# A change to a kernel

A Trainium2 kernel in raw Bass. Each change is traced through the code before it is run; then its result is given, and at the end why.

## The inputs

The reference program's inputs, by name, type and shape:

~~~text
x: float32 [8, 256, 128]
ctx_1024: float32 [8, 256, 128]
L0_attn_W_qkv: float32 [384, 128]
L0_attn_b_qkv: float32 [384]
L0_attn_W_out: float32 [128, 128]
L0_attn_b_out: float32 [128]
L0_xattn_Wq: float32 [128, 128]
L0_xattn_bq: float32 [128]
L0_xattn_Wk: float32 [128, 128]
L0_xattn_bk: float32 [128]
L0_xattn_Wv: float32 [128, 128]
L0_xattn_bv: float32 [128]
L0_ffn_scores: float32 [512, 8]
L0_ffn_expert_weights: float32 [512, 2]
L0_ffn_top_experts: int32 [512, 2]
L0_ffn_w1: float32 [128, 1024]
L0_ffn_w2: float32 [1024, 128]
L1_attn_W_qkv: float32 [384, 128]
L1_attn_b_qkv: float32 [384]
L1_xattn_Wq: float32 [128, 128]
L1_xattn_bq: float32 [128]
L1_xattn_Wk: float32 [128, 128]
L1_xattn_bk: float32 [128]
L1_xattn_Wv: float32 [128, 128]
L1_xattn_bv: float32 [128]
L1_xattn_Wo: float32 [128, 128]
L1_xattn_bo: float32 [128]
L1_ffn_routing_token: float32 [128]
L1_ffn_gamma_l: float32 [128]
L1_ffn_w1_l: float32 [64, 128]
L1_ffn_b1_l: float32 [64]
L1_ffn_w2_l: float32 [128, 64]
L1_ffn_b2_l: float32 [128]
L1_ffn_gamma_h: float32 [128]
L1_ffn_w1_h: float32 [512, 128]
L1_ffn_b1_h: float32 [512]
L1_ffn_w2_h: float32 [128, 512]
L1_ffn_b2_h: float32 [128]
~~~

## The kernel

This version passes the check below. Parts that the changes do not touch are left out, as marked.

~~~python
import concourse.bass as bass
from concourse import mybir
from contextlib import ExitStack
import numpy as np
fp32 = mybir.dt.float32
bf16 = mybir.dt.bfloat16
int32 = mybir.dt.int32
ALU = mybir.AluOpType
ACT = mybir.ActivationFunctionType
AX = mybir.AxisListType
B, S, D = 8, 256, 128
P = 128
NT = S // P
H, DH = 16, 8
# ... lines 15 to 20 stand in the diff
NG = H // G
EPS = 1e-5
L = 4
# ... lines 24 to 36 left out
FIRST = (0, B)
UP_AT = (2, 5, 8, 12, 14)
AHEAD = 2
AHEAD_C = 3
SELF = (0, 2)
def build(nc, t):
    ctx = ExitStack()
    with ctx:
        def sb(name, shape, dt=fp32):
            return ctx.enter_context(nc.sbuf_tensor(name + "_sb", shape, dt))
        def ps(name, shape, dt=fp32):
            return ctx.enter_context(nc.psum_tensor(name, shape, dt))
        def sem(name):
            return ctx.enter_context(nc.semaphore(name))
        x_all = sb("x_all", [P, B * NT, D])
        ctxT = sb("ctxT", [P, B * S])
        ident = sb("ident", [P, P])
        ident_bf = sb("ident_bf", [P, P], bf16)
# ... lines 55 to 61 stand in the diff
        rstd = sb("rstd", [P, 2, NT])
        xn = sb("xn", [P, 2, NT, D])
        xnT = sb("xnT", [P, 2, S])
        qkf = sb("qkf", [P, 2, 2, S])
        rest = sb("rest", [P, 2, S])
        parts = sb("parts", [P, 2, 2, 3, S], bf16)
        stack = sb("stack", [P, 3, 2, HP, S], bf16)
        def max_rows(s3, a):
            return stack[MAXROW::ROWS, s3, a]
        v_aug = sb("v_aug", [P, 4, NT, H, 32])
# ... lines 72 to 79 stand in the diff
        v_ctx = sb("v_ctx", [P, B, NT, D])
        v_one = sb("v_one", [P, 2, NT, D])
# ... lines 82 to 118 left out
        def row():
            first = next(rows_free)
# ... lines 121 to 141 left out
        s1_ps = [ps(f"s1_ps{i}", [P, NT, S]) for i in range(3)]
        s2_ps = [ps(f"s2_ps{i}", [P, NT, S]) for i in range(2)]
# ... lines 144 to 150 stand in the diff
        kv_psum, kv_copied, v_ctx_ready = sem("kv_psum"), sem("kv_copied"), sem("v_ctx_ready")
        ones_ready, stack_clear = sem("ones_ready"), sem("stack_clear")
        filled = [sem(f"filled{i}") for i in range(3)]
        v_aug_ready, pool_const = sem("v_aug_ready"), sem("pool_const")
        stats_ready, mv_ready, rstd_step, rstd_ready, xn_ready = (
            sem("stats_ready"), sem("mv_ready"), sem("rstd_step"), sem("rstd_ready"), sem("xn_ready"))
# ... lines 157 to 162 stand in the diff
        s2_psum, exp_ready, pv_psum, uT_ready = sem("s2_psum"), sem("exp_ready"), sem("pv_psum"), sem("uT_ready")
        u_psum, inv_ready, o_ready = sem("u_psum"), sem("inv_ready"), sem("o_ready")
        oT_psum, oT_ready, y_psum = sem("oT_psum"), sem("oT_ready"), sem("y_psum")
        biased, x_ready = sem("biased"), sem("x_ready")
        causal_step = sem("causal_step")
        sc_psum, mask_step, negmax1_ready, bias_ready, prob_ready = (
            sem("sc_psum"), sem("mask_step"), sem("negmax1_ready"), sem("bias_ready"), sem("prob_ready"))
        probT_psum, probT_ready, o1_psum, inv1_ready, x_mid = (
            sem("probT_psum"), sem("probT_ready"), sem("o1_psum"), sem("inv1_ready"), sem("x_mid"))
# ... lines 172 to 177 left out
        xr_ready, xrT_psum, xrT_ready, light_bias = sem("xr_ready"), sem("xrT_psum"), sem("xrT_ready"), sem("light_bias")
# ... lines 179 to 188 left out
        def has(n, lo):
            return lo <= n < lo + B
# ... lines 191 to 196 left out
        def v_count(n):
            return n + 1 if n < B else max(B, n + 1 - B)
        def in_middle(n):
            return B + AHEAD <= n < 3 * B + AHEAD_C
# ... lines 201 to 203 left out
        def at(lo, first, second):
            return second if lo else first
        def steps_of(lo):
            return range(-3, B) if lo == 0 else range(B - 1, 2 * B + 2)
        def item(m):
            return m if m < B else m + 2 * B
        def batch(n):
            return n % B if n < 2 * B else (n + FT // NT) % B
        def tiles(n):
            return slice(NT * batch(n), NT * batch(n) + NT)
        def last_tiles(b):
            return tiles(3 * B + b)
        def many(n):
            return n if n < B else n - 2 * B
# ... lines 218 to 223 stand in the diff
            return s1_ps[b % 2][:, 0, :].rearrange("p (t d) -> p t d", d=D)
        def light_bank(b):
# ... lines 226 to 231 stand in the diff
            eng.wait_ge(rest_ready, 2 * n + 2)
            eng.tensor_tensor(parts[:, u, :, 2, :], rest[:, :, :], parts[:, u, :, 1, :], ALU.subtract).then_inc(parts_ready, 1)
            eng.wait_ge(parts_ready, n + 1)
        @block.sync
        def _(sp):
            def load_x(c):
                tiles = slice(4 * c, 4 * c + 4)
# ... lines 239 to 245 stand in the diff
                sp.dma_start(max_rows(s3, 1), one_rows[:, :].unsqueeze(1).broadcast_to([2, HP, S])).then_inc(filled[s3], 16)
            sp.wait_ge(ones_ready, 1)
            fill_stack(0)
            load_x(1)
            sp.dma_start(w_att[:, 1:2, :, :], t["w_att"][1:2].rearrange("l w p d -> p l w d")).then_inc(w_cross_in, 16)
            def load_ctx(part):
                half = slice(part * B * S // 2, (part + 1) * B * S // 2)
                sp.dma_start(ctxT[:, half], t["ctxT"][:, half]).then_inc(ctx_in[part], 16)
# ... lines 254 to 274 left out
            def load_stack(n):
                u, s3 = n % 2, n % 3
# ... lines 277 to 295 left out
        def _(pool):
# ... lines 297 to 307 left out
            def clear_stack(s3):
                pool.memset(stack[:, s3].rearrange("p a h n -> p (a h n)").bitcast(fp32), 0.0).then_inc(stack_clear, 1)
            clear_stack(0)
            def rstd_step_(n):
                u = n % 2
                pool.wait_ge(mv_ready, NT * (n + 1))
                pool.tensor_scalar(rstd[:, u, :], mv[:, u, :, 1], EPS, None, ALU.add).then_inc(rstd_step, 1)
                pool.wait_ge(rstd_step, n + 1)
                pool.tensor_tensor(rstd[:, u, :], rstd[:, u, :], minus_half[:, 0:NT], ALU.pow).then_inc(rstd_ready, 1)
# ... lines 317 to 324 stand in the diff
            def v_ctx_bias(b):
                pool.wait_ge(kv_copied, 2 * b + 2)
                pool.tensor_tensor(v_ctx[:, b], v_ctx[:, b], b_vo[:, 1, 0:1, :].broadcast_to([P, NT, D]), ALU.add).then_inc(v_ctx_ready, 1)
            def z_norms(b):
# ... lines 329 to 332 left out
                pool.tensor_scalar(rs, var, EPS, None, ALU.add).then_inc(rn_step, 1)
# ... lines 334 to 377 left out
        def _(act):
# ... lines 379 to 384 left out
            def xnT_copy(n):
                bank = pv_ps[0] if in_middle(n) else prep_ps
                act.wait_ge(xnT_psum, n + 1)
                if n >= 2:
                    if (n - 2) // B == 1:
                        act.wait_ge(qk_psum, n - 1)
                    else:
                        act.wait_ge(v_psum, v_count(n - 2))
                act.activation(xnT[:, n % 2, :], bank[:, 0, :], ACT.Copy).then_inc(xnT_ready, 1)
            def qk_copy(n):
                act.wait_ge(qk_psum, n + 1)
                if n >= 2:
                    if B <= n - 2 < 3 * B:
                        act.wait_ge(sc_psum, n - 2 - B + 1)
                    else:
                        act.wait_ge(parts_ready, many(n - 2) + 1)
                if n == 0:
# ... lines 402 to 427 stand in the diff
            def hidden(q, f):
                c = NC * q + f
# ... lines 430 to 432 left out
                act.activation(d_hT[:, q % 2, f, :], up_bank(c), ACT.Gelu, bias=d_b1[:, f:f + 1]).then_inc(d_h_ready, 1)
            def oT_copy(n):
                act.wait_ge(oT_psum, n + 1)
                if n >= 2:
                    act.wait_ge(y_psum, n - 1)
                act.activation(oT[:, n % 2, :], out_ps[:, 0:S], ACT.Copy).then_inc(oT_ready, 1)
            def softmax_exps(n):
# ... lines 440 to 443 left out
                for k in range(NT):
                    w = P if n >= 2 * B and k == 0 else S
                    act.activation(prob[:, r % 2, k, 0:w], s1_ps[r % 2][:, k, 0:w], ACT.Exp, bias=negbias[:, r % 2, k:k + 1],
                                   scale=D ** -0.5, accum_out=den[:, r % 2, k:k + 1]).then_inc(prob_ready, 1)
# ... lines 448 to 463 left out
            for lo in MANY:
                if lo == B:
                    for i in range(B, 3 * B + 1):
                        expert = i == FFN_STEP
                        if expert:
# ... lines 469 to 475 left out
                            for n in ahead(i, 2):
                                xnT_copy(n)
                            expert_gelus(6, NF)
                        else:
# ... lines 480 to 486 stand in the diff
                                softmax_exps(i)
                            for n in ahead(i, 2):
                                xnT_copy(n)
                            if i == B:
                                oT_copy(B - 1)
                ups = 0
                kv_done = 0 if lo == 0 else B
                for i in steps_of(lo):
                    x = prepared(i, lo)
                    for h in range(H):
                        if has(i, lo):
                            exps(i, h)
                        if i == 2 * B and h in UP_AT:
                            if ups == 0:
                                act.wait_ge(d_in, 96)
# ... lines 502 to 528 stand in the diff
                act.wait_ge(shifted_ready, j + 1)
                act.activation(e_row[:, :], shifted[:, :], ACT.Exp).then_inc(e_ready, 1)
            def branch_copies(q):
                for b in (2 * q, 2 * q + 1):
                    act.wait_ge(d_y_psum, 2 * b + 1)
                    act.activation(heavy[:, NT * b:NT * b + NT, :], heavy_bank(b), ACT.Copy).then_inc(heavy_copied, 1)
                    act.wait_ge(d_y_psum, 2 * b + 2)
                    act.activation(x_all[:, last_tiles(b), :], light_bank(b), ACT.Copy).then_inc(light_done, 1)
# ... lines 537 to 549 left out
        def _(dve):
# ... lines 551 to 573 left out
            def ln_apply(n):
                u = n % 2
                dve.wait_ge(rstd_ready, n + 1)
                if n >= 2:
                    dve.wait_ge(xnT_psum, n - 1)
                for k in range(NT):
                    i = dve.tensor_scalar(xn[:, u, k, :], x_all[:, tiles(n).start + k, :], mv[:, u, k, 0:1], rstd[:, u, k:k + 1],
# ... lines 581 to 626 stand in the diff
                x2 = x_all[:, tiles(item(n)), :]
                dve.tensor_tensor(x2, out_ps[:, 0:S].rearrange("p (t d) -> p t d", d=D), x2, ALU.add).then_inc(x_ready, 1)
            def v_copy_one(n):
                r = n - B
                dve.wait_ge(v_psum, v_count(n))
                if r >= 2:
                    dve.wait_ge(o1_psum, r - 1)
                bank = pv_ps[1] if in_middle(n) else prep_ps
# ... lines 635 to 657 left out
            def residual_one(n):
                r, first = n - B, tiles(n).start
# ... lines 660 to 717 left out
            def fold_gamma():
                dve.wait_ge(d_in, 96)
                dve.tensor_scalar(d_w1[:, 0:NC - 1, :], d_w1[:, 0:NC - 1, :], gamma[:, 0:1], D ** 0.5, ALU.mult, ALU.mult).then_inc(d_folded, 1)
                dve.tensor_scalar(d_w1[:, NC - 1, :], d_w1[:, NC - 1, :], gamma[:, 1:2], D ** 0.5, ALU.mult, ALU.mult).then_inc(d_folded, 1)
                dve.memset(ones[:, :], 1.0).then_inc(s_row_ready, 1)
                dve.memset(k_inv[:, :], 1.0 / KEFF).then_inc(s_row_ready, 1)
                dve.memset(level[:, 0:1], S / KEFF * float(np.exp(LEVEL0))).then_inc(chain, 1)
            for lo in MANY:
                if lo == B:
# ... lines 727 to 737 stand in the diff
                            residual_one(i - 1)
                        if 0 < i - FFN_STEP <= FT:
                            f_residual(i - FFN_STEP - 1)
                        for n in ahead(i, 1):
# ... lines 742 to 749 stand in the diff
                            residual(B - 1)
                        if i == B + 3:
# ... lines 752 to 754 left out
                for i in steps_of(lo):
                    x = prepared(i, lo)
                    for h in range(H):
                        ln = x if lo else i + 3
                        if h == at(lo, 0, 1) and ln is not None:
                            ln_stats(ln)
                        if has(i + 1, lo):
                            row_max(i + 1, h)
                        if h == 2 and ln is not None:
# ... lines 764 to 778 stand in the diff
                            if h == 3:
                                z_norm_stats(i - 2 - B)
# ... lines 781 to 785 left out
            dve.tensor_copy(s_row[:, :], pv_ps[0][0:B, 0, :]).then_inc(s_row_ready, 1)
# ... lines 787 to 874 left out
        def _(pe):
            pe.wait_ge(pool_const, 4)
            def xn_transpose(n):
                u = n % 2
                bank = pv_ps[0] if in_middle(n) else prep_ps
                pe.wait_ge(xn_ready, n + 1)
                for k in range(NT):
                    i = pe.transpose(bank[:, 0, k * P:(k + 1) * P], xn[:, u, k, :], ident[:, :])
                i.then_inc(xnT_psum, 1)
            def qk_project(n):
                u, l = n % 2, n // B
                pe.wait_ge(xnT_ready, n + 1)
                if n == 0:
                    pe.wait_ge(w_in, 48)
                i = pe.matmul(prep_ps[:, 0, :], w_att[:, l, 0, :], xnT[:, u, :], start=True, stop=True)
                if l == 1:
                    i.then_inc(qk_psum, 1)
                    return
                pe.matmul(prep_ps[:, 1, :], w_att[:, l, 1, :], xnT[:, u, :] if l in SELF else ctxT[:, S * batch(n):S * batch(n) + S],
                          start=True, stop=True).then_inc(qk_psum, 1)
            def kv_project(b):
# ... lines 896 to 901 left out
                first = S * b
                pe.matmul(s2_ps[b % 2][:, 0, :], w_att[:, 1, 1, :], ctxT[:, first:first + S], start=True, stop=True)
                for k in range(NT):
                    i = pe.matmul(s2_ps[b % 2][:, 1, k * D:(k + 1) * D], ctxT[:, first + k * P:first + (k + 1) * P], w_att[:, 1, 2, :],
                                  start=True, stop=True)
                i.then_inc(kv_psum, 1)
            def v_project(n):
                u, l = n % 2, n // B
                bank = pv_ps[1] if in_middle(n) else prep_ps
                for k in range(NT):
# ... lines 912 to 971 stand in the diff
            def xr_transpose(b):
                pe.wait_ge(xr_ready, b + 1)
                for k in range(NT):
                    i = pe.transpose(prep_ps[:, 0, k * P:(k + 1) * P], xr[:, b % 2, k, :], ident[:, :])
                i.then_inc(xrT_psum, 1)
            def out_project(n):
                pe.wait_ge(oT_ready, n + 1)
                for k in range(NT):
                    i = pe.matmul(out_ps[:, k * D:(k + 1) * D], oT[:, n % 2, k * P:(k + 1) * P], w_att[:, item(n) // B, 3, :],
                                  start=True, stop=True)
                i.then_inc(y_psum, 1)
# ... lines 983 to 1002 left out
            def prob_transpose(n):
# ... lines 1004 to 1007 left out
                bank = s2_ps[r % 2][:, :, :].rearrange("p t q -> p (t q)")
# ... lines 1009 to 1050 left out
            for lo in MANY:
                if lo == B:
                    for i in range(B, 3 * B + 1):
                        if i == B:
                            weighted_sum(B - 1, 3)
# ... lines 1056 to 1062 stand in the diff
                        if expert:
                            expert_transpose()
# ... lines 1065 to 1071 stand in the diff
                        for n in ahead(i, 1):
                            pe.wait_ge(qk_ready, 2 * n)
                            qk_project(n)
                        if expert:
                            expert_up(4)
# ... lines 1077 to 1087 stand in the diff
                            expert_up(7)
                        if 0 < i - FFN_STEP <= FT:
# ... lines 1090 to 1092 left out
                        for n in ahead(i, 1):
                            if n >= 2 * B:
                                pe.wait_ge(v_ready, v_count(n - 1))
# ... lines 1096 to 1104 left out
                    pe.wait_ge(v_ready, v_count(3 * B + AHEAD_C - 1))
                ups = 0
                prep_free = (qk_ready, 2 * (3 * B + AHEAD_C)) if lo else None
                kv_done = 0 if lo == 0 else B
                for i in steps_of(lo):
                    x = prepared(i, lo)
                    if i == B:
# ... lines 1112 to 1127 stand in the diff
                                pe.wait_ge(xrT_ready, 2)
# ... lines 1129 to 1183 stand in the diff
                    i = pe.transpose(pv_ps[1][:, 0, k * B:(k + 1) * B], weight[:, k * P:(k + 1) * P], ident[0:B, 0:B])
                i.then_inc(w_psum, 1)
            def down(q):
                pe.wait_ge(xrT_ready, B)
# ... lines 1188 to 1211 left out
            pe.wait_ge(xrT_ready, B - 1)
            xr_transpose(B - 1)
            for q in range(5):
                if 1 <= q < 4:
                    pe.wait_ge(xrT_ready, 2 * q + 2)
                    up(q)
                if q >= 1:
                    down(q - 1)
def laid_out(i):
# ... lines 1221 to 1240 stand in the diff
    out["f_w2"] = i["L0_ffn_w2"].reshape(NF, P, D).transpose(1, 0, 2)
    out["f_ew"] = i["L0_ffn_expert_weights"].reshape(FT, P, 2).transpose(1, 0, 2)
    out["d_w1"] = np.concatenate([i["L1_ffn_w1_h"].T, pad(i["L1_ffn_w1_l"].T, 1)], 1).reshape(D, NC, P)
    out["d_w2"] = np.concatenate([i["L1_ffn_w2_h"].T, pad(i["L1_ffn_w2_l"].T, 0)], 0).reshape(NC, P, D).transpose(1, 0, 2)
    out["d_b1"] = np.concatenate([i["L1_ffn_b1_h"], pad(i["L1_ffn_b1_l"], 0)]).reshape(NC, P).T
    out["d_b2"] = np.stack([i["L1_ffn_b2_h"], i["L1_ffn_b2_l"]])
    out["gamma"] = np.stack([i["L1_ffn_gamma_h"], i["L1_ffn_gamma_l"]], -1)
# ... lines 1248 to 1259 left out
~~~

## The check

Each version is built for the chip and then run in the instruction-level simulator with its race detector on. The run must end, and the outputs must be finite and agree with the reference within bounds. A version can fail by a data race, a semaphore race, a deadlock, NaN or inf, wrong values, a read of memory that it has not written, or a refusal by the build. The simulator fills memory that was never written with NaN and refuses most reads of bytes that still belong to an earlier tile. The race detector takes semaphore waits and drains, with what follows from them, as order. Queue order serves between TensorE's matmuls and transposes, except in the row-tile case below; on another engine it does not order a compute instruction's write after an earlier compute instruction's read, whatever the distance. It also counts as data races, when nothing orders them, two engines on one PSUM bank and 32-partition quadrant, reads included; two matmuls from different row tiles of one tiling mode into one bank and quadrant; and two Pool instructions in which different Q7 cores both read or both write the same 16 partitions, the cores being counted from each operand's start partition. A wait on an engine's compute instruction covers its earlier compute instructions. Most reads of SBUF or PSUM bytes last written under another tensor's name are refused, padding included.

## Change 1, to the kernel above

~~~diff
--- before.py
+++ after.py
@@ -15,6 +15,7 @@
 HP = H // 2
 ROWS = P // 2
 MAXROW = ROWS - 2
+UW = DH + 1
 TERMS = ((0, 0), (0, 1), (0, 2), (1, 0), (1, 1), (2, 0))
 STACKED = 16 * 2 * len(TERMS)
 G = 4
@@ -55,7 +56,8 @@
         minus_half = sb("minus_half", [P, FT])
         one_rows = sb("one_rows", [2, S], bf16)
         w_att = sb("w_att", [P, L, 4, D])
-        b_qk = sb("b_qk", [P, L, 2])
+        b_qkv = sb("b_qkv", [P, L, 3])
+        bv_cols = sb("bv_cols", [P, 2, P])
         b_vo = sb("b_vo", [P, L, 2, D])
         stats = sb("stats", [P, 2, NT, 6])
         mv = sb("mv", [P, 2, NT, 2])
@@ -72,8 +74,8 @@
         negmax = sb("negmax", [P, 2, NT, H], bf16)
         maxrow = sb("maxrow", [DH, 2, 2, S], bf16)
         probT = sb("probT", [P, 8, NT, S])
-        uT = sb("uT", [P, 2, NG, S])
-        den_inv = sb("den_inv", [P, NT, H])
+        uT = sb("uT", [P, 2, 2, S])
+        den_inv = sb("den_inv", [P, H, 2])
         o_tok = sb("o_tok", [P, 2, NT, D])
         oT = sb("oT", [P, 2, S])
         k_ctx = sb("k_ctx", [P, B * S])
@@ -144,7 +146,7 @@
         pv_ps = [ps("pv_ps", [P, 2, S]), s1_ps[2]]
         prep_ps = ps("prep_ps", [P, 2, S])
         out_ps = ps("out_ps", [P, 512])
-        prep_bf = prep_ps[:, :, :].bitcast(bf16)
+        maxT_bank = (out_ps[:, S:2 * S].bitcast(bf16)[0:DH, 0:S], prep_ps[:, 1, :].bitcast(bf16)[0:DH, 0:S])
         x_in = [sem(f"x_in{i}") for i in range(4)]
         w_in, w_cross_in, w_rest_in = sem("w_in"), sem("w_cross_in"), sem("w_rest_in")
         ctx_in = [sem(f"ctx_in{i}") for i in range(2)]
@@ -157,6 +159,7 @@
         xnT_psum, xnT_ready, qk_psum, qk_ready = sem("xnT_psum"), sem("xnT_ready"), sem("qk_psum"), sem("qk_ready")
         part1_ready, rest_ready, parts_ready = sem("part1_ready"), sem("rest_ready"), sem("parts_ready")
         v_psum, v_ready = sem("v_psum"), sem("v_ready")
+        bv_ready, fold_psum, bias_folded = sem("bv_ready"), sem("fold_psum"), sem("bias_folded")
         stacked = [sem(f"stacked{i}") for i in range(3)]
         s1_psum, max_ready, maxT_psum, maxT_ready = sem("s1_psum"), sem("max_ready"), sem("maxT_psum"), sem("maxT_ready")
         max_in = [[sem(f"max_in{i}{hf}") for hf in range(2)] for i in range(3)]
@@ -218,6 +221,8 @@
         out_ps2 = out_ps[:, :].rearrange("p (t q) -> p t q", q=S)
         def max_column(h):
             return h // 8 * 8 + h % 2 * 4 + h // 2 % 4
+        def max_head(h):
+            return h ^ 1
         def up_bank(c):
             return (s1_ps if c < NC else s2_ps)[c % 2][:, :, :].rearrange("p t q -> p (t q)")
         def heavy_bank(b):
@@ -226,6 +231,12 @@
             return (prep_ps, out_ps2)[b % 2][:, 0, :].rearrange("p (t d) -> p t d", d=D)
         def split(eng, m):
             n, u = m, m % 2
+            eng.wait_ge(qk_ready, 2 * item(m) + 2)
+            if m >= 1:
+                eng.wait_ge(parts_ready, m)
+            if m >= 2:
+                eng.wait_ge(stacked[(m - 2) % 3], STACKED * ((m - 2) // 3 + 1))
+            eng.tensor_copy(parts[:, u, :, 0, :], qkf[:, u]).then_inc(part1_ready, 1)
             eng.wait_ge(part1_ready, n + 1)
             eng.tensor_tensor(rest[:, :, :], qkf[:, u], parts[:, u, :, 0, :], ALU.subtract).then_inc(rest_ready, 1)
             eng.tensor_tensor(parts[:, u, :, 1, :], qkf[:, u], parts[:, u, :, 0, :], ALU.subtract).then_inc(rest_ready, 1)
@@ -239,7 +250,7 @@
                 sp.dma_start(x_all[:, tiles, :], t["x"].rearrange("b (t p) d -> p (b t) d", p=P)[:, tiles, :]).then_inc(x_in[c], 16)
             load_x(0)
             sp.dma_start(w_att[:, 0:1, :, :], t["w_att"][0:1].rearrange("l w p d -> p l w d")).then_inc(w_in, 16)
-            sp.dma_start(b_qk[:, :, :], t["b_qk"]).then_inc(w_in, 16)
+            sp.dma_start(b_qkv[:, :, :], t["b_qkv"]).then_inc(w_in, 16)
             sp.dma_start(b_vo[:, :, :, :].rearrange("p l w d -> p (l w d)"), t["b_vo"].rearrange("l w d -> (l w d)").partition_broadcast(P)).then_inc(w_in, 16)
             def fill_stack(s3):
                 sp.wait_ge(stack_clear, s3 + 1)
@@ -317,8 +328,7 @@
             def add_bias(m):
                 n = item(m)
                 l = n // B
-                if m == 0:
-                    pool.wait_ge(w_in, 48)
+                pool.wait_ge(bias_folded, 1 if l == 0 else 2)
                 pool.wait_ge(xn_ready, n + 1)
                 x2 = x_all[:, tiles(n), :]
                 pool.tensor_tensor(x2, x2, b_vo[:, l, 1:2, :].broadcast_to([P, NT, D]), ALU.add).then_inc(biased, 1)
@@ -402,26 +412,40 @@
                     act.wait_ge(w_in, 48)
                 for a in range(1 if n // B == 1 else 2):
                     act.activation(qkf[:, n % 2, a, :], prep_ps[:, a, :], ACT.Identity,
-                                   bias=b_qk[:, n // B, a:a + 1]).then_inc(qk_ready, 2 if n // B == 1 else 1)
+                                   bias=b_qkv[:, n // B, a:a + 1]).then_inc(qk_ready, 2 if n // B == 1 else 1)
             def kv_copy(b):
                 act.wait_ge(kv_psum, b + 1)
                 act.activation(k_ctx[:, S * b:S * b + S], s2_ps[b % 2][:, 0, :], ACT.Identity,
-                               bias=b_qk[:, 1, 1:2]).then_inc(kv_copied, 1)
+                               bias=b_qkv[:, 1, 1:2]).then_inc(kv_copied, 1)
                 act.activation(v_ctx[:, b].rearrange("p t d -> p (t d)"), s2_ps[b % 2][:, 1, :], ACT.Copy).then_inc(kv_copied, 1)
             def max_copy(n, hf):
                 act.wait_ge(maxT_psum, 2 * n + hf + 1)
                 if n >= 2:
                     act.wait_ge(max_in[(n - 2) % 3][hf], 16 * ((n - 2) // 3 + 1))
-                act.activation(maxrow[:, n % 2, hf, :], prep_bf[0:8, 0, 0:S], ACT.Copy).then_inc(maxT_ready, 1)
+                act.activation(maxrow[:, n % 2, hf, :], maxT_bank[hf], ACT.Copy).then_inc(maxT_ready, 1)
             def place_max(n, hf):
                 u, s3 = n % 2, n % 3
                 act.wait_ge(maxT_ready, 2 * n + hf + 1)
                 act.dma_start(max_rows(s3, 0)[:, HP // 2 * hf:HP // 2 * (hf + 1), :], maxrow[:, u, hf, :]).then_inc(max_in[s3][hf], 16)
-            def u_copy(n, gb):
-                act.wait_ge(pv_psum, NG * n + 2 * gb + 2)
+            def u_copy(n):
+                act.wait_ge(pv_psum, NG * n + NG)
                 if n >= 2:
-                    act.wait_ge(u_psum, 2 * (n - 1))
-                act.activation(uT[:, n % 2, 2 * gb:2 * gb + 2, :], pv_ps[0][:, :, :], ACT.Copy).then_inc(uT_ready, 1)
+                    act.wait_ge(u_psum, n - 1)
+                act.activation(uT[:, n % 2], pv_ps[0][:, :, :], ACT.Copy).then_inc(uT_ready, 1)
+            def v_copy(m):
+                n = item(m)
+                act.wait_ge(v_psum, v_count(n))
+                if m in (0, 2):
+                    act.wait_ge(v_aug_ready, m + 2)
+                if m >= 4:
+                    act.wait_ge(pv_psum, NG * (m - 3))
+                act.activation(v_aug[:, m % 4, :, :, 0:DH].rearrange("p t h d -> p (t h) d"),
+                               prep_ps[:, 0, :].rearrange("p (h d) -> p h d", d=DH), ACT.Copy).then_inc(v_ready, 1)
+            def value_biases():
+                act.wait_ge(pool_const, 4)
+                act.wait_ge(w_in, 48)
+                for e, l in enumerate((0, 3)):
+                    act.activation(bv_cols[:, e, :], ident[:, :], ACT.Identity, bias=b_qkv[:, l, 2:3], scale=0.0).then_inc(bv_ready, 1)
             def xrT_copy(b):
                 act.wait_ge(xrT_psum, b + 1)
                 act.activation(xrT[:, S * b:S * b + S], prep_ps[:, 0, :], ACT.Copy).then_inc(xrT_ready, 1)
@@ -480,7 +504,7 @@
                             if B <= i - 1 < 3 * B:
                                 probT_copy(i - 1)
                             if i == B:
-                                u_copy(B - 1, 1)
+                                u_copy(B - 1)
                             for n in ahead(i, 1):
                                 qk_copy(n)
                             if i < 3 * B:
@@ -502,27 +526,33 @@
                                 act.wait_ge(s2_psum, 2 * H * B)
                             hidden(0, ups)
                             ups += 1
-                        if h == 3 and has(i, lo):
-                            max_copy(i, 1)
-                        if h == 4 and has(i, lo):
-                            place_max(i, 1)
-                        if h == 1 and has(i - 1, lo):
-                            u_copy(i - 1, 1)
-                        if h == 3 and x is not None:
-                            xnT_copy(x)
+                        if h == 3:
+                            if has(i, lo):
+                                if x is not None:
+                                    act.wait_ge(xnT_psum, x + 1)
+                                max_copy(i, 1)
+                                place_max(i, 1)
+                            if x is not None:
+                                xnT_copy(x)
+                            if has(i - 1, lo):
+                                u_copy(i - 1)
                         if h in KV_AT.get(i, ()):
                             kv_copy(kv_done)
                             kv_done += 1
                         if h == 7 and x is not None:
                             qk_copy(x)
-                        if h == 10 and has(i, lo):
-                            u_copy(i, 0)
-                        if h == 11 and has(i + 1, lo):
-                            max_copy(i + 1, 0)
-                        if h == 12 and has(i + 1, lo):
-                            place_max(i + 1, 0)
-                        if h == 11 and has(i - 1, lo):
-                            oT_copy(i - 1)
+                        if (i, h) == (-3, 7):
+                            value_biases()
+                        if h == 11:
+                            if has(i + 1, lo):
+                                if has(i - 1, lo):
+                                    act.wait_ge(oT_psum, i)
+                                max_copy(i + 1, 0)
+                                place_max(i + 1, 0)
+                            if has(i - 1, lo):
+                                oT_copy(i - 1)
+                            if x is not None and has(i + 3, lo):
+                                v_copy(i + 3)
                         if h == 0 and lo == B and has(i - 3, lo):
                             xrT_copy(i - 3 - B)
             def shift_exp(j):
@@ -581,46 +611,35 @@
                                           ALU.subtract, ALU.mult)
                     if k == NT - 1:
                         i.then_inc(xn_ready, 1)
-            def part1(m):
-                u = m % 2
-                dve.wait_ge(qk_ready, 2 * item(m) + 2)
-                if m >= 2:
-                    dve.wait_ge(stacked[(m - 2) % 3], STACKED * ((m - 2) // 3 + 1))
-                dve.tensor_copy(parts[:, u, :, 0, :], qkf[:, u]).then_inc(part1_ready, 1)
-                if m in FIRST:
-                    split(dve, m)
-            def v_copy(m):
+            def v_copy_ahead(m):
                 n = item(m)
                 dve.wait_ge(v_psum, v_count(n))
-                if m == 0:
-                    dve.wait_ge(w_in, 48)
-                if m in (0, 2):
-                    dve.wait_ge(v_aug_ready, m + 2)
-                if m >= 4:
-                    dve.wait_ge(pv_psum, NG * (m - 3))
-                bank = pv_ps[1] if in_middle(n) else prep_ps
-                for k in range(NT):
-                    i = dve.tensor_tensor(v_aug[:, m % 4, k, :, 0:DH], bank[:, 0, k * D:(k + 1) * D].rearrange("p (h d) -> p h d", d=DH),
-                                          b_vo[:, n // B, 0, :].rearrange("p (h d) -> p h d", d=DH), ALU.add)
-                    if k == NT - 1:
-                        i.then_inc(v_ready, 1)
+                dve.wait_ge(pv_psum, NG * (m - 3))
+                dve.tensor_copy(v_aug[:, m % 4, :, :, 0:DH].rearrange("p t h d -> p (t h) d"),
+                                pv_ps[1][:, 0, :].rearrange("p (h d) -> p h d", d=DH)).then_inc(v_ready, 1)
+            def fold_bias(e):
+                bank = (out_ps[:, 0:D], prep_ps[:, 0, 0:D])[e]
+                dve.wait_ge(fold_psum, e + 1)
+                b_out = b_vo[:, (0, 3)[e], 1, :]
+                dve.tensor_tensor(b_out, bank, b_out, ALU.add).then_inc(bias_folded, 1)
             def row_max(n, h):
                 c = H * n + h
                 dve.wait_ge(s1_psum, c + 1)
                 if h == 0 and n >= 2:
                     dve.wait_ge(maxT_psum, 2 * (n - 1))
-                dve.tensor_reduce(negmax[:, n % 2, :, max_column(h)], s1_ps[c % 3][:, :, :], axis=AX.X, op=ALU.max,
+                dve.tensor_reduce(negmax[:, n % 2, :, max_column(max_head(h))], s1_ps[c % 3][:, :, :], axis=AX.X, op=ALU.max,
                                   negate=True).then_inc(max_ready, 1)
-            def normalise(n, k):
+            def normalise(n):
                 u = n % 2
-                dve.wait_ge(u_psum, 2 * n + k + 1)
-                if n >= 2 and k == 0:
+                dve.wait_ge(u_psum, n + 1)
+                if n >= 2:
                     dve.wait_ge(oT_psum, n - 1)
-                u4 = out_ps[:, :].rearrange("p (h d) -> p h d", d=32)
-                dve.reciprocal(den_inv[:, k, :], u4[:, :, DH]).then_inc(inv_ready, 1)
-                dve.wait_ge(inv_ready, 2 * n + k + 1)
-                dve.tensor_tensor(o_tok[:, u, k, :].rearrange("p (h d) -> p h d", d=DH), u4[:, :, 0:DH],
-                                  den_inv[:, k, :].unsqueeze(2).broadcast_to([P, H, DH]), ALU.mult).then_inc(o_ready, 1)
+                strips = out_ps[:, :].rearrange("p (j e) -> p j e", e=32)
+                dve.reciprocal(den_inv[:, :, :], strips[:, :, DH:2 * UW:UW]).then_inc(inv_ready, 1)
+                dve.wait_ge(inv_ready, n + 1)
+                dve.tensor_tensor(o_tok[:, u].rearrange("p t (j s d) -> p (t j) s d", s=2, d=DH),
+                                  strips[:, :, 0:2 * UW].rearrange("p j (s e) -> p j s e", e=UW)[:, :, :, 0:DH],
+                                  den_inv[:, :, :].unsqueeze(3).broadcast_to([P, H, 2, DH]), ALU.mult).then_inc(o_ready, 1)
             def residual(n):
                 dve.wait_ge(y_psum, n + 1)
                 dve.wait_ge(biased, n + 1)
@@ -727,11 +746,9 @@
                     fold_gamma()
                     for i in range(B, 3 * B + 1):
                         if i == B:
-                            normalise(B - 1, 0)
+                            normalise(B - 1)
                         if B <= i < 3 * B:
                             softmax_bias(i)
-                        if i == B:
-                            normalise(B - 1, 1)
                         for n in ahead(i, 3):
                             ln_stats(n)
                         if B <= i - 1 < 3 * B:
@@ -742,8 +759,9 @@
                             if 2 * B <= n < 3 * B:
                                 v_copy_one(n)
                             elif n >= 3 * B:
-                                part1(many(n))
-                                v_copy(many(n))
+                                if many(n) in FIRST:
+                                    split(dve, many(n))
+                                v_copy_ahead(many(n))
                         for n in ahead(i, 3):
                             ln_apply(n)
                         if i == B:
@@ -764,15 +782,13 @@
                             ln_apply(ln)
                         if h == 3 and i == -3:
                             prepare_v_aug(slice(2, 4), 2)
-                        if h == 4 and has(i - 1, lo):
-                            normalise(i - 1, 0)
                         if h == 7 and has(i - 1, lo):
-                            normalise(i - 1, 1)
-                        if h == at(lo, 9, 8) and x is not None and has(i + 3, lo):
-                            part1(i + 3)
-                        if h == 14 and x is not None:
-                            if has(i + 3, lo):
-                                v_copy(i + 3)
+                            normalise(i - 1)
+                        if (i, h) == (-3, 9):
+                            split(dve, 0)
+                            fold_bias(0)
+                        if (i, h) == (B - 1, 9) and lo == 0:
+                            fold_bias(1)
                         if h == 15 and has(i - 1, lo):
                             residual(i - 1)
                         if lo == B and has(i - 2, lo):
@@ -912,60 +928,74 @@
                     src = xnT[:, u, k * P:(k + 1) * P] if l in SELF else ctxT[:, S * batch(n) + k * P:S * batch(n) + (k + 1) * P]
                     i = pe.matmul(bank[:, 0, k * D:(k + 1) * D], src, w_att[:, l, 2, :], start=True, stop=True)
                 i.then_inc(v_psum, 1)
-            def scores_for_max(n, hp):
-                c, s3 = H * n + 2 * hp, n % 3
-                if hp == 0:
-                    pe.wait_ge(stacked[s3], STACKED * (n // 3 + 1))
-                    if n < 3:
-                        pe.wait_ge(filled[s3], 16)
-                if c >= 2:
-                    pe.wait_ge(max_ready, c - 1)
-                for k in range(NT):
-                    for p in range(2):
-                        rows = slice(ROWS * p, ROWS * p + MAXROW)
-                        i = pe.matmul(s1_ps[(c + p) % 3][:, k, :], stack[rows, s3, 0, hp, k * P:(k + 1) * P], stack[rows, s3, 1, hp, :],
-                                      start=True, stop=True)
-                        if k == NT - 1:
-                            i.then_inc(s1_psum, 1)
+            def fold_matmul(e):
+                bank = (out_ps[:, 0:D], prep_ps[:, 0, 0:D])[e]
+                pe.wait_ge(bv_ready, 2)
+                pe.matmul(bank, bv_cols[:, e, :], w_att[:, (0, 3)[e], 3, :], start=True, stop=True).then_inc(fold_psum, 1)
             def max_transpose(n, hf):
                 pe.wait_ge(max_ready, H * n + 8 * hf + 8)
                 for k in range(NT):
-                    i = pe.transpose(prep_bf[0:8, 0, k * P:(k + 1) * P], negmax[:, n % 2, k, 8 * hf:8 * hf + 8], ident_bf[:, :])
+                    i = pe.transpose(maxT_bank[hf][:, k * P:(k + 1) * P], negmax[:, n % 2, k, 8 * hf:8 * hf + 8], ident_bf[:, :])
                 i.then_inc(maxT_psum, 1)
-            def scores(n, h):
+            def scores(n, h, k):
                 c, s3 = H * n + h, n % 3
-                if h % 8 == 0:
-                    pe.wait_ge(max_in[s3][h // 8], 16 * (n // 3 + 1))
-                if c >= 2:
-                    pe.wait_ge(exp_ready, c - 1)
                 rows = slice(ROWS * (h % 2), ROWS * (h % 2) + MAXROW + 1)
-                for k in range(NT):
-                    i = pe.matmul(s2_ps[c % 2][:, k, :], stack[rows, s3, 1, h // 2, k * P:(k + 1) * P], stack[rows, s3, 0, h // 2, :],
-                                  start=True, stop=True)
-                i.then_inc(s2_psum, 1)
+                i = pe.matmul(s2_ps[c % 2][:, k, :], stack[rows, s3, 1, h // 2, k * P:(k + 1) * P], stack[rows, s3, 0, h // 2, :],
+                              start=True, stop=True)
+                if k == NT - 1:
+                    i.then_inc(s2_psum, 1)
+            def scores_for_max(n, h, k):
+                c, s3 = H * n + h, n % 3
+                p, hp = max_head(h) % 2, h // 2
+                rows = slice(ROWS * p, ROWS * p + MAXROW)
+                i = pe.matmul(s1_ps[c % 3][:, k, :], stack[rows, s3, 0, hp, k * P:(k + 1) * P], stack[rows, s3, 1, hp, :],
+                              start=True, stop=True)
+                if k == NT - 1:
+                    i.then_inc(s1_psum, 1)
+            def both_scores(n, h, second, first):
+                c, d = H * n + h, H * (n + 1) + h
+                if second:
+                    if h % 8 == 0:
+                        pe.wait_ge(max_in[n % 3][h // 8], 16 * (n // 3 + 1))
+                    if c >= 2:
+                        pe.wait_ge(exp_ready, c - 1)
+                if first:
+                    if h == 0:
+                        pe.wait_ge(stacked[(n + 1) % 3], STACKED * ((n + 1) // 3 + 1))
+                        if n + 1 < 3:
+                            pe.wait_ge(filled[n + 1], 16)
+                    if d >= 3:
+                        pe.wait_ge(max_ready, d - 2)
+                for k in range(NT):
+                    if second:
+                        scores(n, h, k)
+                    if first:
+                        scores_for_max(n + 1, h, k)
             def weighted_sum(n, g):
                 pe.wait_ge(exp_ready, H * n + G * (g + 1))
                 if g == 0:
                     pe.wait_ge(v_ready, v_count(item(n)))
-                if g % 2 == 0 and n + g >= 1:
-                    pe.wait_ge(uT_ready, 2 * n + g // 2)
-                for k in range(NT):
-                    for j in range(G):
-                        i = pe.matmul(pv_ps[0][32 * j:32 * j + 32, g % 2, :], v_aug[:, n % 4, k, G * g + j, :],
-                                      probT[:, (G * g + j) % 8, k, :], start=(k == 0), stop=(k == NT - 1))
+                    if n >= 1:
+                        pe.wait_ge(uT_ready, n)
+                v_cols = v_aug[:, n % 4].rearrange("p t h e -> p t (h e)")
+                for k in range(NT):
+                    for q in range(G):
+                        h, j = G * g + q, q ^ (g % 2)
+                        first = 32 * h - UW * (q % 2)
+                        i = pe.matmul(pv_ps[0][32 * j:32 * j + 32, g // 2, :], v_cols[:, k, first:first + 32], probT[:, h % 8, k, :],
+                                      start=(g % 2 == 0 and k == 0), stop=(g % 2 == 1 and k == NT - 1))
                 i.then_inc(pv_psum, 1)
-            def u_transpose(n, k):
-                if k == 0:
-                    pe.wait_ge(uT_ready, 2 * n + 2)
-                    if n >= 1:
-                        pe.wait_ge(x_ready, n)
-                else:
-                    pe.wait_ge(o_ready, 2 * n + 1)
-                for g in range(NG):
-                    i = pe.transpose(out_ps[:, g * P:(g + 1) * P], uT[:, n % 2, g, k * P:(k + 1) * P], ident[:, :])
+            def u_transpose(n):
+                pe.wait_ge(uT_ready, n + 1)
+                if n >= 1:
+                    pe.wait_ge(x_ready, n)
+                for k in range(NT):
+                    for hf in range(2):
+                        c = (2 * k + hf) * P
+                        i = pe.transpose(out_ps[:, c:c + P], uT[:, n % 2, hf, k * P:(k + 1) * P], ident[:, :])
                 i.then_inc(u_psum, 1)
             def o_transpose(n):
-                pe.wait_ge(o_ready, 2 * n + 2)
+                pe.wait_ge(o_ready, n + 1)
                 for k in range(NT):
                     i = pe.transpose(out_ps[:, k * P:(k + 1) * P], o_tok[:, n % 2, k, :], ident[:, :])
                 i.then_inc(oT_psum, 1)
@@ -1056,7 +1086,6 @@
                             pe.wait_ge(max_ready, H * B)
                         expert = i == FFN_STEP
                         if i == B + 1:
-                            pe.wait_ge(uT_ready, 2 * B)
                             pe.wait_ge(x_ready, B)
                         if B <= i < 3 * B:
                             scores_one(i)
@@ -1065,7 +1094,7 @@
                             expert_up(0)
                             expert_up(1)
                         if i == B:
-                            u_transpose(B - 1, 0)
+                            u_transpose(B - 1)
                         if expert:
                             expert_up(2)
                             expert_up(3)
@@ -1077,11 +1106,8 @@
                             expert_up(5)
                         for n in ahead(i, 2):
                             pe.wait_ge(xnT_ready, n)
-                            if i == B:
-                                pe.wait_ge(uT_ready, 2 * B - 1)
                             xn_transpose(n)
                         if i == B:
-                            u_transpose(B - 1, 1)
                             pe.wait_ge(exp_ready, H * B)
                         if expert:
                             expert_up(6)
@@ -1112,16 +1138,14 @@
                         pe.wait_ge(probT_ready, 2 * B)
                         pe.wait_ge(xnT_ready, 3 * B + AHEAD_C)
                         pe.wait_ge(v_ready, v_count(3 * B + AHEAD_C - 1))
+                    if lo and i == B - 1:
                         pe.wait_ge(x_mid, 2 * B)
                     if x == B:
                         pe.wait_ge(w_rest_in, 16)
                     for h in range(H):
                         if (i, h) == (0, 0):
                             pe.wait_ge(kv_copied, 2 * B)
-                        if has(i, lo):
-                            scores(i, h)
-                        if has(i + 1, lo) and h % 2 == 0:
-                            scores_for_max(i + 1, h // 2)
+                        both_scores(i, h, has(i, lo), has(i + 1, lo))
                         if i == 2 * B and h in UP_AT:
                             if ups == 0:
                                 pe.wait_ge(d_folded, 2)
@@ -1129,55 +1153,70 @@
                                 pe.wait_ge(max_ready, 2 * H * B)
                             up(0, [ups])
                             ups += 1
-                        if h == 1 and has(i - 1, lo):
-                            weighted_sum(i - 1, 3)
-                        if h == 3 and has(i, lo):
-                            if prep_free:
-                                pe.wait_ge(*prep_free)
-                            max_transpose(i, 1)
-                            prep_free = (maxT_ready, 2 * i + 2)
-                        if h == 3 and has(i - 1, lo):
-                            u_transpose(i - 1, 0)
-                        if h == 4 and x is not None:
-                            if prep_free:
-                                pe.wait_ge(*prep_free)
-                            xn_transpose(x)
-                            prep_free = (xnT_ready, x + 1)
-                        if h % G == 1 and h >= G and has(i, lo):
-                            weighted_sum(i, h // G - 1)
-                        if h == 6 and has(i - 1, lo):
-                            u_transpose(i - 1, 1)
-                        if h == 7 and x is not None:
-                            qk_project(x)
-                            prep_free = (qk_ready, 2 * (x + 1))
-                        if h == 11 and has(i - 1, lo):
-                            o_transpose(i - 1)
-                        if h == 10 and has(i + 1, lo):
-                            if prep_free:
-                                pe.wait_ge(*prep_free)
-                            max_transpose(i + 1, 0)
-                            prep_free = (maxT_ready, 2 * (i + 1) + 1)
                         if h in KV_AT.get(i, ()):
                             kv_project(kv_done)
                             kv_done += 1
-                        if h == 14 and x is not None and x // B != 1:
-                            if prep_free:
+                        if h == 3:
+                            if prep_free and (has(i, lo) or x is not None):
                                 pe.wait_ge(*prep_free)
-                            v_project(x)
-                            prep_free = (v_ready, v_count(x))
-                        if h == 15 and has(i - 1, lo):
-                            out_project(i - 1)
-                        if h == 15 and lo == B and has(i - 2, lo) and i - 2 < lo + B - 1:
-                            if prep_free:
+                            if has(i, lo):
+                                max_transpose(i, 1)
+                                prep_free = (maxT_ready, 2 * i + 2)
+                            if x is not None:
+                                xn_transpose(x)
+                            if has(i - 1, lo):
+                                weighted_sum(i - 1, 3)
+                        if h == 7:
+                            if has(i - 1, lo):
+                                u_transpose(i - 1)
+                            if x is not None:
+                                if prep_free:
+                                    pe.wait_ge(*prep_free)
+                                qk_project(x)
+                                prep_free = (qk_ready, 2 * (x + 1))
+                            if i == -3:
+                                fold_matmul(0)
+                            if lo == 0 and i == B - 1:
                                 pe.wait_ge(*prep_free)
-                            xr_transpose(i - 2 - B)
-                            prep_free = (xrT_ready, i - 2 - B + 1)
+                                fold_matmul(1)
+                                prep_free = (bias_folded, 2)
+                            if has(i, lo):
+                                weighted_sum(i, 0)
+                        if h == 11:
+                            if has(i + 1, lo):
+                                if has(i, lo):
+                                    pe.wait_ge(maxT_ready, 2 * i + 1)
+                                if i == -1:
+                                    pe.wait_ge(bias_folded, 1)
+                                if has(i - 1, lo):
+                                    pe.wait_ge(o_ready, i)
+                                max_transpose(i + 1, 0)
+                            if has(i - 1, lo):
+                                o_transpose(i - 1)
+                            if x is not None and x // B != 1:
+                                pe.wait_ge(*prep_free)
+                                v_project(x)
+                                prep_free = (v_ready, v_count(x))
+                            if has(i, lo):
+                                weighted_sum(i, 1)
+                        if h == 15:
+                            if has(i - 1, lo):
+                                if has(i + 1, lo):
+                                    pe.wait_ge(maxT_ready, 2 * (i + 1) + 1)
+                                out_project(i - 1)
+                            if lo == B and has(i - 2, lo) and i - 2 < lo + B - 1:
+                                if prep_free:
+                                    pe.wait_ge(*prep_free)
+                                xr_transpose(i - 2 - B)
+                                prep_free = (xrT_ready, i - 2 - B + 1)
+                            if has(i, lo):
+                                weighted_sum(i, 2)
             pe.wait_ge(x_ready, 2 * B)
             pe.wait_ge(v_ready, v_count(4 * B - 1))
             pe.wait_ge(maxT_ready, 4 * B)
             pe.wait_ge(max_ready, 2 * H * B)
             pe.wait_ge(exp_ready, 2 * H * B)
-            pe.wait_ge(uT_ready, 4 * B)
+            pe.wait_ge(uT_ready, 2 * B)
             def weight_transpose():
                 pe.wait_ge(weight_ready, 1)
                 for k in range(NT):
@@ -1221,20 +1260,22 @@
     def pad(a, axis):
         return np.concatenate([a, np.zeros(a.shape[:axis] + (P - a.shape[axis],) + a.shape[axis + 1:], a.dtype)], axis)
     perm = np.arange(D).reshape(HP, 2, DH).transpose(1, 2, 0).reshape(-1)
+    o_order = np.array([[(4 * (2 * hf + ((j & 1) ^ s)) + (j ^ (j & 1) ^ s)) * DH + d for s in range(2) for d in range(DH)]
+                        for hf in range(2) for j in range(G)]).reshape(-1)
     wqkv = i["L0_attn_W_qkv"].T
     bqkv = i["L0_attn_b_qkv"]
     out = {"x": i["x"], "ctxT": i["ctx_1024"].reshape(B * S, D).T}
     none, nob = np.zeros((D, D), np.float32), np.zeros(D, np.float32)
     w3, b3 = i["L1_attn_W_qkv"].T, i["L1_attn_b_qkv"]
     out["w_att"] = np.stack([
-        np.stack([wqkv[:, 0:D][:, perm], wqkv[:, D:2 * D][:, perm], wqkv[:, 2 * D:], i["L0_attn_W_out"].T]),
+        np.stack([wqkv[:, 0:D][:, perm], wqkv[:, D:2 * D][:, perm], wqkv[:, 2 * D:], i["L0_attn_W_out"].T[o_order]]),
         np.stack([i["L0_xattn_Wq"], i["L0_xattn_Wk"], i["L0_xattn_Wv"], none]),
         np.stack([w3[:, 0:D], w3[:, D:2 * D], w3[:, 2 * D:], none]),
-        np.stack([i["L1_xattn_Wq"][:, perm], i["L1_xattn_Wk"][:, perm], i["L1_xattn_Wv"], i["L1_xattn_Wo"]])])
-    out["b_qk"] = np.stack([np.stack([bqkv[0:D][perm], bqkv[D:2 * D][perm]], -1),
-                            np.stack([i["L0_xattn_bq"], i["L0_xattn_bk"]], -1),
-                            np.stack([b3[0:D], b3[D:2 * D]], -1),
-                            np.stack([i["L1_xattn_bq"][perm], i["L1_xattn_bk"][perm]], -1)], 1)
+        np.stack([i["L1_xattn_Wq"][:, perm], i["L1_xattn_Wk"][:, perm], i["L1_xattn_Wv"], i["L1_xattn_Wo"][o_order]])])
+    out["b_qkv"] = np.stack([np.stack([bqkv[0:D][perm], bqkv[D:2 * D][perm], bqkv[2 * D:][o_order]], -1),
+                            np.stack([i["L0_xattn_bq"], i["L0_xattn_bk"], nob], -1),
+                            np.stack([b3[0:D], b3[D:2 * D], nob], -1),
+                            np.stack([i["L1_xattn_bq"][perm], i["L1_xattn_bk"][perm], i["L1_xattn_bv"][o_order]], -1)], 1)
     out["b_vo"] = np.stack([np.stack([bqkv[2 * D:], i["L0_attn_b_out"]]), np.stack([i["L0_xattn_bv"], nob]),
                             np.stack([b3[2 * D:], nob]), np.stack([i["L1_xattn_bv"], i["L1_xattn_bo"]])])
     out["f_w1"] = i["L0_ffn_w1"].reshape(D, NF, P)
~~~

### Trace

1. Hunks in order.
- `UW = 9`. `b_qk` becomes `b_qkv` and gains a column; `bv_cols` is new; `uT` is halved; `den_inv` is reshaped to [P,16,2].
- `maxT_bank` puts half 0 in the upper half of `out_ps` and half 1 in the upper half of `prep_ps`. New semaphores are `bv_ready`, `fold_psum`, `bias_folded`. `max_head` is new.
- `split` takes over the first copy. `add_bias` waits `bias_folded`.
- On ACT, `max_copy`, `u_copy`, `v_copy` and `value_biases` change.
- On DVE, `v_copy_ahead`, `fold_bias`, `row_max` and a single `normalise` change.
- On PE, `both_scores`, `weighted_sum`, `u_transpose` and the slot schedule at h = 3, 7, 11, 15 change. The host side adds `o_order`.

2. `weighted_sum` packing. The slice starts at `first = 32 * h - UW * (q % 2)`. For h=0 it is 0:32. For h=1 it is 23:55, so head 1 lands on rows 9..17 of its strip and the rest is padding. For g=1, j=q^1: h=4 goes to strip 1 at offset 0, h=5 to strip 0 at offset 9. Strip 0 therefore holds h=0 and h=5 without overlap, provided columns 9..31 of `v_aug` are zero. `prepare_v_aug` is left out; its waits of 2 and 4 fit two steps per half, but the fill is not printed.

3. Does a `start` wipe a partial sum? `pv_ps[0]` is 2×256 fp32, one 2 KiB bank. Per the Trainium skill's PSUM page, `first_mm` clears bits over bank × quadrant and leaves data. Starts occur at g=0 and g=2, k=0, once per quadrant. g=1 accumulates before g=2 starts, and half 0 is complete when g=2 clears the bits. g=3 adds to half 1 only. The sums survive.

4. Normalisation indices. `u_transpose` puts (k, hf) at column (2k+hf)*128, making 16 strips of 32. Denominators `8:18:9` are columns 8 and 17, shape [P,16,2], matching `den_inv`. The product has operands [P,16,2,8], three free dimensions; `(t j)` merges with stride 16. For `o_order`, strip j=1, s=0, hf=0 gives head 4*1+0=4, and s=1 gives head 1, agreeing with step 2. Only one input is in PSUM.

5. Is `den_inv` overwritten while still read? `reciprocal` for n waits `u_psum` n+1. PE reached that transpose after `o_transpose(n-1)`, which waited `o_ready` n. The earlier read is ordered.

6. Bias fold. `bv_cols` is ident*0+bias, so the matmul gives sum_p bv[p]·Wout[p,:] in every row, with both permuted by `o_order`. Probabilities divided by their sum add to one, so moving the bias is exact algebra. ACT waits `pool_const` 4 and `w_in` 48. DVE reaches `b_vo` through `fold_psum`, behind PE's `w_in` wait. At (-3,7) ACT fills after `qk_copy(0)`, PE multiplies after `qk_project(0)`, and DVE folds at h=9; nothing in that chain needs `add_bias(0)`.

7. Who protects `fold_matmul(1)` in `prep_ps`? PE waits `prep_free` = `maxT_ready` 16 first. In the middle phase no printed wait names `bias_folded` before `qk_project`. However `u_transpose(7)` precedes it and waits `x_ready` 7, given by `residual(6)` at DVE h=15, after `fold_bias(1)` at h=9. That orders the read. For fold 0 in `out_ps`, the next writer `max_transpose(0,0)` waits `bias_folded` 1. Closed.

8. `prep_ps` at h=3. PE writes `max_transpose(i,1)`, then `xn_transpose(x)`, in one bank. ACT first waits `xnT_psum` x+1 and only then copies the maxima, so ACT and PE never meet there. The later `xnT_ready` wait in `qk_project` covers the earlier max copy on ACT. With x None, `prep_free` is `maxT_ready` 2i+2. At h=7 and h=11 PE waits `qk_ready` and later `v_ready`.

9. `out_ps` at h=11. PE waits `maxT_ready` 2i+1 and `o_ready` i, then writes max and o transposes. ACT waits `oT_psum` i before `max_copy`. At h=15 `out_project` waits `oT_ready` and `maxT_ready` 2i+3. `u_transpose(i)` in the next step waits `x_ready` i, i.e. `residual(i-1)`. For i=0 there is no out-project, but `uT_ready` 1 comes from ACT after `max_copy(1,0)`. On entering the second phase, `x_mid` 2B is now waited at i=B-1, before this bank is used at h=11; which bank the expert FFN output takes is left out.

10. Row tiles and scores. `scores` uses row tile h%2 into `s2_ps[c%2]`; `scores_for_max` uses the opposite tile into `s1_ps[c%3]`. Where d-3 lies in the same phase, bank d%3 was last written at d-3 from the other row tile; `max_ready` d-2 shows that DVE has read d-3, which followed its completion. d=0,1,2 use fresh banks. `s2_ps` is held by `exp_ready` c-1. `max_column(max_head(h))` keeps the true head in its place, and h^1 stays inside each group of eight.

11. Could the later schedule hang? `exps(i,8)` needs group 0, issued at PE h=7; `both_scores(i,8)` needs only exp 6. Group 3 of i-1 comes at h=3, before slot 4 is reused. `u_copy(i-1)` at ACT h=3 follows it, and `u_transpose` at PE h=7 follows that. DVE `normalise` at h=7 follows `row_max(i+1,7)`, whose scores PE already issued. `max_transpose(i+1,0)` at h=11 needs row max 7. No cycle appears.

12. `v_copy` and `split`. m=4 waits `pv_psum` 4, given at step 1 h=3, before ACT h=11. The 256 PSUM values read as 32 heads × 8 match (t h). `v_ready` moves between ACT and DVE behind PE waits. `split(m)` waits `parts_ready` m before rewriting `rest`, so m=1 on Pool follows m=0 on DVE, and m=8 on DVE follows m=7. Pool touches only SBUF.

13. At i=B the removed `uT_ready` waits are covered by `u_transpose(B-1)`, which waits `uT_ready` B before `xn_transpose` uses `pv_ps[0]`. `pv_ps[0]` returns in the second phase after `xnT_ready`. Space shrinks: `uT` loses 4 KiB and `bv_cols` adds 1 KiB.

14. No fault survives. The riskiest new access is DVE's read of `prep_ps` in `fold_bias(1)`, closed by `pe.wait_ge(x_ready, n)` in `u_transpose(7)`. Residual doubt lies in the unprinted padding fill and the unprinted middle-phase banks. The forecast is a pass.

Verdict before the run: it passes the check (chance of passing: 82 in 100).

### Result

The version passed the check. It also gave the right result on a Trainium2 chip.

## Why change 1 passed

A near version failed with a data race:

~~~text
PsumBankConflict: PSUM bank conflict (core 0): PE WRITE(prep_ps) and the earlier Activation READ(prep_ps) both use PSUM bank 6, partitions 0-31, and nothing orders them: the earlier instruction is Activation instruction #37 and engine PE is only synchronized with Activation instructions through #34.
Prior Instruction I-849 : ACT Activation wait:S[maxT_psum]>=2 out=[dt.bfloat16@maxrow_sb_set+256:[[1024, 8], [1, 256]]] in=[dt.bfloat16@prep_ps_set+512:[[1024, 8], [1, 256]], 0, 1, 0] func=ActivationFunctionType.Copy  update:S[maxT_ready]++1
[cut]
~~~

From that version to this one:

~~~diff
--- before.py
+++ after.py
@@ -233,4 +233,6 @@
             n, u = m, m % 2
             eng.wait_ge(qk_ready, 2 * item(m) + 2)
+            if m >= 1:
+                eng.wait_ge(parts_ready, m)
             if m >= 2:
                 eng.wait_ge(stacked[(m - 2) % 3], STACKED * ((m - 2) // 3 + 1))
@@ -527,4 +529,6 @@
                         if h == 3:
                             if has(i, lo):
+                                if x is not None:
+                                    act.wait_ge(xnT_psum, x + 1)
                                 max_copy(i, 1)
                                 place_max(i, 1)
@@ -542,4 +546,6 @@
                         if h == 11:
                             if has(i + 1, lo):
+                                if has(i - 1, lo):
+                                    act.wait_ge(oT_psum, i)
                                 max_copy(i + 1, 0)
                                 place_max(i + 1, 0)
~~~

The easiest place to break is step `h == 3`. PE writes `max_transpose(i, 1)` into the upper half of `prep_ps`, then `xn_transpose(x)` into its lower half, with no wait for ACT's read between them. Both halves are one 2 KiB bank. ACT must read the maxima from it in `max_copy(i, 1)`, and `maxT_psum` alone lets that read start while PE is still writing the next transpose.

The near version's message shows this. The read waits `maxT_psum` >= 2, so n = 0 and hf = 1. It reads `prep_ps` at bf16 offset 512 of 1024, and PE writes the same bank 6 without being ordered after it. The PE write is likely `xn_transpose(x)`, which the message does not name.

Here `act.wait_ge(xnT_psum, x + 1)` puts the read after both transposes. The next PE write, `qk_project(x)`, waits `xnT_ready` x + 1, which ACT raises after `max_copy`, so it is ordered too. Where x is None no transpose follows.

`act.wait_ge(oT_psum, i)` does the same for `out_ps` at `h == 11`, and `eng.wait_ge(parts_ready, m)` orders reuse of `rest`; no run shows either removed alone (not run). The rule is the check's own: two engines on one bank and 32-partition quadrant must be ordered, reads included. The Trainium skill's PSUM page gives the same rule for the chip.

The trace in hindsight. Step 8 decided it: it names the shared bank, the `xnT_psum` x+1 wait and the later `xnT_ready` wait; steps 9 and 12 close the two sister places. These two statements are false. Step 8 ends: "At h=7 and h=11 PE waits `qk_ready` and later `v_ready`". At h = 7 `qk_project(x)` itself waits `xnT_ready` x + 1; `qk_ready` is what PE waits at h = 11 before `v_project(x)`, and `v_ready` comes after that. The order still holds. Step 11: "`both_scores(i,8)` needs only exp 6". At h = 8 it also waits `max_in[n % 3][1]`, and, when first scores are due, `max_ready` d - 2. Those come from `place_max(i, 1)` at ACT h = 3 and from earlier row maxima, so no cycle follows. Steps 2 (padding fill), 7 (`prepared` at i = B - 1), 9 (the FFN's bank), 11 (the body of `exps`), 12 (Pool's `split` calls) and 13 (middle-phase use) rested on left-out lines. The result settles the padding and middle-phase doubts for this version.

To carry over. When two PE results are placed in one PSUM bank and 32-partition quadrant with no wait for the first one's reader between them, check that the reader of the first waits for the second write too, and that the next PE write waits for that reader.
